# A change to a kernel

A Trainium2 kernel in raw Bass. Each change is traced through the code before it is run; then its result is given, and at the end why.

## The reference

~~~python
import numpy as np
import jax
import jax.numpy as jnp
def _softmax(x, axis=-1):
    return jax.nn.softmax(x, axis=axis)
def _gelu(x):
    return jax.nn.gelu(x, approximate=True)
def _silu(x):
    return jax.nn.silu(x)
def _sigmoid(x):
    return jax.nn.sigmoid(x)
def _layernorm(x, axis=-1, eps=1e-05):
    m = jnp.mean(x, axis=axis, keepdims=True)
    v = jnp.var(x, axis=axis, keepdims=True)
    return (x - m) / jnp.sqrt(v + eps)
def _scatter_add(tgt, idx, src, axis=0):
    return tgt.at[idx].add(src)
def _segment_sum(src, seg, n):
    return jax.ops.segment_sum(src, seg, n)
kernel_name = 'mk_adj_preln_d2_adj_r2_26a72e'
def setup_inputs(seed: int=0):
    np.random.seed(seed)
    _w = jnp.asarray
    def _rec_inputs():
        import jax
        import jax.numpy as jnp
        _gk = jax.random.key(seed)
        x = -0.000929 + 1 * jax.random.normal(jax.random.fold_in(_gk, 1), (8192, 128), jnp.float32)
        _a = jax.random.bernoulli(jax.random.fold_in(_gk, 2), 0.00195312, (8192, 8192))
        _a = jnp.logical_or(_a, jnp.swapaxes(_a, -1, -2))
        _a = jnp.logical_or(_a, jnp.eye(8192, dtype=bool))
        adj = _a.astype(jnp.int32)
        return (x, adj)
    x, adj = _rec_inputs()
    def _L0_gnn_setup():
        import jax, jax.numpy as jnp
        import numpy as np
        N = 4096
        IN = 128
        OUT = 128
        THR = 0.0001
        ALPHA = 0.2
        NEG = -1000000000.0
        key = jax.random.key(seed)
        k1, k2, k3, k4 = jax.random.split(key, 4)
        inp = jax.random.normal(k1, (N, IN), jnp.float32)
        W = jax.random.normal(k2, (IN, OUT), jnp.float32) * (1.414 * np.sqrt(2.0 / (IN + OUT)))
        a = jax.random.normal(k3, (2 * OUT, 1), jnp.float32) * (1.414 * np.sqrt(2.0 / (2 * OUT + 1)))
        adj = jax.random.randint(k4, (N, N), 0, 2, jnp.int32)
        return {'input': inp, 'W': W, 'a': a, 'adj': adj, 'M': N}
    _L0_gnn_all = _L0_gnn_setup()
    _L0_gnn_in = {k: v for k, v in _L0_gnn_all.items() if k in ('W', 'a')}
    del _L0_gnn_all
    def _L1_gnn_setup():
        import jax, jax.numpy as jnp
        import numpy as np
        ALPHA = 0.2
        NEG_INF = -9000000000000000.0
        key = jax.random.key(seed)
        k1, k2, k3, k4 = jax.random.split(key, 4)
        N, F_IN, F_OUT = (4096, 128, 128)
        h = jax.random.normal(k1, (N, F_IN), dtype=jnp.float32)
        adj = jax.random.randint(k2, (N, N), 0, 2, dtype=jnp.int32)
        W = jax.random.normal(k3, (F_IN, F_OUT), dtype=jnp.float32) * (1.414 / np.sqrt(F_IN))
        a = jax.random.normal(k4, (2 * F_OUT, 1), dtype=jnp.float32) * (1.414 / np.sqrt(2 * F_OUT))
        return {'h': h, 'adj': adj, 'W': W, 'a': a}
    _L1_gnn_all = _L1_gnn_setup()
    _L1_gnn_in = {k: v for k, v in _L1_gnn_all.items() if k in ('W', 'a')}
    del _L1_gnn_all
    return {'x': x, 'adj': adj, 'L0_gnn_W': _L0_gnn_in['W'], 'L0_gnn_a': _L0_gnn_in['a'], 'L1_gnn_W': _L1_gnn_in['W'], 'L1_gnn_a': _L1_gnn_in['a']}
def reference(x, adj, L0_gnn_W, L0_gnn_a, L1_gnn_W, L1_gnn_a):
    import jax
    import jax.numpy as jnp
    def _L0_gnn_ref(input, W, a, adj, M):
        import jax, jax.numpy as jnp
        import numpy as np
        N = 4096
        IN = 128
        OUT = 128
        THR = 0.0001
        ALPHA = 0.2
        NEG = -1000000000.0
        h = input @ W
        a_src = a[:OUT, 0]
        a_dst = a[OUT:, 0]
        e = jax.nn.leaky_relu((h[:M] @ a_src)[:, None] + (h @ a_dst)[None, :], negative_slope=ALPHA)
        valid = (adj[:M] > 0) & (h.sum(axis=1) != 0)[None, :]
        att = jax.nn.softmax(jnp.where(valid, e, NEG), axis=1)
        att = jnp.where(valid, att, 0.0)
        L = valid.sum(axis=1).astype(h.dtype)
        top = att.max(axis=1)
        attention = jnp.where(att >= THR, att, 0.0) * L[:, None]
        attention = jnp.where((top > THR)[:, None], attention, 0.0)
        h_prime = attention @ h
        return jax.nn.elu(h[:M] + h_prime)
    def _L1_gnn_ref(h, adj, W, a):
        import jax, jax.numpy as jnp
        import numpy as np
        ALPHA = 0.2
        NEG_INF = -9000000000000000.0
        Wh = h @ W
        F_out = W.shape[1]
        e_src = Wh @ a[:F_out, 0]
        e_dst = Wh @ a[F_out:, 0]
        e = jax.nn.leaky_relu(e_src[:, None] + e_dst[None, :], negative_slope=ALPHA)
        attention = jax.nn.softmax(jnp.where(adj > 0, e, NEG_INF), axis=1)
        h_prime = attention @ Wh
        return h_prime
    h = jnp.maximum(_layernorm(x, axis=-1), 0.0)
    x = x + _L0_gnn_ref(h, L0_gnn_W, L0_gnn_a, adj, 8192)
    h = jnp.maximum(_layernorm(x, axis=-1), 0.0)
    x = x + _L1_gnn_ref(h, adj, L1_gnn_W, L1_gnn_a)
    return x
_drawn_inputs = setup_inputs
def setup_inputs(seed=0):
    import zlib
    import numpy as np
    out = dict(_drawn_inputs(seed))
    spreads = {}
    factors = {'L1_gnn_a': 8.0}
    for name, (base, spread) in spreads.items():
        noise = np.random.default_rng([zlib.crc32(name.encode()), seed]).standard_normal(out[name].shape)
        drawn = base * np.exp(spread * noise) if base else spread * noise
        out[name] = jnp.asarray(drawn.astype(out[name].dtype))
    for name, factor in factors.items():
        out[name] = (out[name] * factor).astype(out[name].dtype)
    return out
~~~

## The kernel

This version passes the check below. Parts that the changes do not touch are left out, as marked.

~~~python
import math
from contextlib import ExitStack
import concourse.bass as bass
from concourse import mybir
ALU = mybir.AluOpType
ACT = mybir.ActivationFunctionType
AX = mybir.AxisListType
F32 = mybir.dt.float32
BF16 = mybir.dt.bfloat16
U8 = mybir.dt.uint8
U16 = mybir.dt.uint16
I32 = mybir.dt.int32
N = 8192
F = 128
P = 128
T = N // P
FZ = F + 1
HZ = F + 3
ALPHA = 0.2
# ... lines 20 to 24 left out
BP = P // 4
ADJS = 3
ACCS = 3
# ... lines 28 to 31 left out
QT = T // Q
QN = QT * P
XP = 8
XQ = 4
UN = 6
LEAD = 4
LOOPS = (T - LEAD) // UN
G = 8
GW = G * P
NG = T // G
BK = 4
HALVES = 2
COLS = 2
LC = N // BK // COLS
CT = T // COLS
SBT = 8
SUBS = CT // SBT
NSUB = T // SBT
PIECES = HALVES * BK * BK
ORDER = [3, 0, 1, 2, 4, 5, 6, 7]
KEPT = COLS * ORDER[0]
PASSES = list(range(NG * COLS)) + [KEPT + 1] + [COLS * g + c for g in ORDER[1:] for c in range(COLS)]
# ... lines 54 to 59 stand in the diff
HALF = 0.5
FAST_SPREAD = 85.0
REACH = 20.0
SHIFT = 30.0
MARGIN = 0.01
R_LIMIT = math.exp((1.0 - ALPHA) * REACH)
SMALL = 1e-30
NEVER = 1e30
def kernel_program(nc, x, adj, W0, a0, W1, a1, out):
# ... lines 69 to 74 left out
    def sem(name):
        if name not in sems:
            sems[name] = ctx.enter_context(nc.semaphore(name))
        return sems[name]
    with ctx:
# ... lines 80 to 83 left out
        r_row = part(N, N)
# ... lines 85 to 88 left out
        h_all = sb("h_all", [P, T, HZ])
        half_step = sb("half_step", [P, 1])
        piece_rows = sb("piece_rows", [P, T * BK * COLS], I32)
        ident = sb("ident", [P, P])
        ones = sb("ones", [P, P])
# ... lines 94 to 96 left out
        W_exts = [sb(f"W_ext{i}", [P, F + 4]) for i in range(2)]
# ... lines 98 to 102 left out
        extremes = sb("extremes", [P, 3])[:]
        extreme = sb("extreme", [P, 1])
        extreme_diag = sb("extreme_diag", [P, 3])
        z_sums = sb("z_sums", [P, XP])
        z_sum_all = sb("z_sum_all", [P, 1])[:]
        verdict = sb("verdict", [P, 1])
        sd_next = sb("sd_next", [P, T, 3])
# ... lines 110 to 115 left out
        sd_col = sb("sd_col", [P, T, 3])
        D_col = sb("D_col", [P, T])
        rho_col = sb("rho_col", [P, T])
        r_col = sb("r_col", [P, T])
# ... lines 120 to 123 left out
        lin = sb("lin", [P, T])
        top = sb("top", [P, 1])
        low = sb("low", [P, 1])
        base = sb("base", [P, 1])
        exp_bias = sb("exp_bias", [P, 3])
        flag = sb("flag", [P, 3])
# ... lines 130 to 137 left out
        scale = sb("scale", [P, UN])
# ... lines 139 to 145 left out
        psum = ps("psum", 8 * 512)
        def bank(i, banks=1):
            return psum[:, i * 512:(i + banks) * 512]
# ... lines 149 to 168 left out
        turned = sem("edges_turned")
        edges_stored = sem("edges_stored")
        adj_pieces = adj.rearrange("r (w n) -> (r w) n", n=LC)
        p = "p_"
# ... lines 173 to 179 stand in the diff
        Wa_done = sem(p + "Wa_done")
        W_ext_ready = sem(p + "W_ext_ready")
# ... lines 182 to 184 left out
        z_turned = [sem(p + f"z_turned{i}") for i in range(2)]
        zT_ready = [sem(p + f"zT_ready{i}") for i in range(2)]
        h_done = [sem(p + f"h_done{i}") for i in range(2)]
        h_kept = [sem(p + f"h_kept{i}") for i in range(2)]
        sd_kept = sem(p + "sd_kept")
        h1_stored = sem(p + "h1_stored")
        h1_loaded = sem(p + "h1_loaded")
        extremes_ready = sem(p + "extremes_ready")
# ... lines 193 to 209 stand in the diff
        D_set = sem(p + "D_set")
        first_loaded = sem(p + "first_loaded")
# ... lines 212 to 234 left out
        x_all = part(N, N).rearrange("p (t f) -> p t f", f=F)
# ... lines 236 to 241 left out
        zTs = [yy, ye]
        r_diag = hr
        xo = hr
        sds = [sd_col, sd_next]
        ref = base
        D_next, rho_next, r_next = [sd_col[:].rearrange("p t k -> p (t k)")[:, i * T:(i + 1) * T] for i in range(3)]
        D_inv = invalid
        no_edges = lin
        mean_cols = hr[:, 0:P]
        TP = T // XP
# ... lines 252 to 254 left out
            return ap.rearrange("(g p t) f -> g p t f", g=NG, p=P)[i]
        def quarters(ap, i):
# ... lines 257 to 274 stand in the diff
        def acc_tile(g, k):
            b = bank(g % 2 * (G // 2) + k // 2)
            return b[:, k % 2 * 256:k % 2 * 256 + FZ]
        def sums_of(g):
            four = bank(g % 2 * (G // 2), G // 2).rearrange("p (k c) -> p k c", c=256)
            return four[:, :, F]
        def counts_at(g):
# ... lines 282 to 289 stand in the diff
            h, k, a = r // (BK * BK), r // BK % BK, r % BK
            return g, c, h, k, a
# ... lines 292 to 313 left out
        def turn_edges(dve, turn, h, s):
            at = place(turn, s)
            if s == 0:
                dve.wait_ge(masked, turn * PIECES + (h + 1) * BK * BK)
            if at // SUBS in (KEPT + 1, KEPT + 2):
                dve.wait_ge(edges_stored, 16 * SUBS)
            nc.vector.transpose(edge_words[:, slot(at), h],
                                pack_words[h][:, s * SBT:(s + 1) * SBT])\
                .then_inc(turned, 1)
        def pool_fast(pool):
# ... lines 324 to 335 left out
            nc.gpsimd.memset(ident[:], 0.0).then_inc(ident_made, 1)
            pool.wait_ge(ident_made, 1)
            nc.gpsimd.affine_select(out=ident[:], in_=ident[:], compare_op=ALU.not_equal, fill=1.0,
# ... lines 339 to 356 stand in the diff
        def store_last(eng, half, which):
            eng.wait_ge(half_ready, half + 1)
            mine = slice(half * TP // 2, (half + 1) * TP // 2)
            for q, block in quarters(out, ORDER[NG - 1])[2 * which:2 * which + 2]:
                eng.dma_start(block[:, mine, :], tiles(xo)[q, mine]).then_inc(out_stored, 16)
        def sync_fast(sp):
            def load_weights(layer, W_in, a_in):
                sp.dma_start(W_exts[layer][:, 0:F], W_in).then_inc(w_loaded[layer], 16)
                sp.dma_start(a_threes[layer][:, 0:1], a_in[0:F, :]).then_inc(w_loaded[layer], 16)
                sp.dma_start(a_threes[layer][:, 1:2], a_in[F:2 * F, :]).then_inc(w_loaded[layer], 16)
# ... lines 367 to 384 left out
            def load_h1(i):
                if i == 0:
                    sp.wait_ge(h1_stored, 16 * READY)
                sp.wait_ge(summed, (NG - 1) * T + (i + 1) * TP)
                sp.dma_start(h_all[:, part_of(1, i), 0:F], h1_mid[i].rearrange("p (t f) -> p t f", f=F))\
                    .then_inc(first_loaded if i == 0 else h1_loaded, 16)
            def store_r(no, t0, t1):
                sp.wait_ge(rows_ready, no + 1)
                sp.dma_start(r_mid.rearrange("o (t p) -> (o t) p", p=P)[t0:t1], r_rows[0:t1 - t0, :]).then_inc(r_stored, 16)
                sp.wait_ge(r_stored, 16 * (no + 1))
# ... lines 395 to 405 stand in the diff
            load_r(1, slice(3 * GW, N))
            for g in range(1, NG - 1):
# ... lines 408 to 410 left out
                if g == KEPT // COLS - 1:
                    for s in range(SUBS):
# ... lines 413 to 419 stand in the diff
            sp.wait_ge(edges_stored, 16 * SUBS)
# ... lines 421 to 428 left out
            def store_out(g):
                sp.wait_ge(acc_read, NG + g + 1)
                for q, block in quarters(out, ORDER[g]):
                    sp.dma_start(block, tiles(xo)[q]).then_inc(out_stored, 16)
            def load_residual(g):
                if g >= 1:
# ... lines 435 to 441 stand in the diff
            for g in range(NG):
# ... lines 443 to 450 left out
        def scalar_fast(act):
            def deviation(layer, no, c):
                act.wait_ge(var_ready[layer], no + 1)
                nc.scalar.activation(std[:, c], var[:, c], ACT.Sqrt).then_inc(std_ready[layer], 1)
            def warm_up(i, function):
                nc.scalar.activation(warm[:, i:i + 1], ones[:, 0:1], function)
            def keep_first_zT(i):
# ... lines 458 to 464 stand in the diff
                    .then_inc(zT_ready[1], 1)
            def next_exps(t0, t1):
                d, c = sd_next[:, t0:t1, 1], slice(t0, t1)
                nc.scalar.activation(rho_next[:, c], d, ACT.Exp, scale=1.0 - ALPHA, bias=exp_bias[:, 1:2])
                nc.scalar.activation(r_next[:, c], sd_next[:, t0:t1, 0], ACT.Exp, scale=ALPHA - 1.0, bias=exp_bias[:, 1:2])\
# ... lines 470 to 476 stand in the diff
                    nc.scalar.activation(D_next[:, half_of(i, half)], ps[:, :, F + 1], ACT.Exp, scale=ALPHA,
                                         bias=exp_bias[:, 0:1]).then_inc(D_next_ready, 1)
            def keep_first_h():
                act.wait_ge(x_stored, 16)
# ... lines 481 to 490 stand in the diff
                if i < READY:
                    act.wait_ge(x_stored, 16 * (i + 1))
                for half in range(2):
                    keep_sd(i, half)
                    if i == READY:
                        act.wait_ge(summed, (NG - 1) * T + (READY + 1) * TP)
                    act.wait_ge(D_next_ready, 2 * i + half - 1)
# ... lines 498 to 504 stand in the diff
                next_exps(0 if i == 1 else i * TP, (i + 1) * TP)
            def set_D(t0, t1):
                nc.scalar.activation(h_all[:, t0:t1, F:FZ], D_next[:, t0:t1].rearrange("p (t o) -> p t o", o=1),
                                     ACT.Identity).then_inc(D_set, 1)
            def elu(g):
# ... lines 510 to 516 left out
                nc.scalar.activation(ye, ye, ACT.Exp, scale=-1.0).then_inc(y_exp_ready, 1)
            def make_hr(g):
# ... lines 519 to 521 left out
                for t in range(G):
                    b = g * G + t
# ... lines 524 to 543 stand in the diff
            for i in range(PIECES):
                if i == 6:
                    deviation(0, 1, slice(T // 2, T))
# ... lines 547 to 557 stand in the diff
                        deviation(1, s // COLS - 2, part_of(1, s // COLS - 2))
                    if s % COLS == 0 and s >= 4 and i == 29:
                        keep_zT(s // COLS - 2)
# ... lines 561 to 583 left out
        def tensor_fast(pe):
# ... lines 585 to 600 left out
            def turn_z(layer, i):
# ... lines 602 to 605 left out
                for t in range(TP):
                    last = nc.tensor.transpose(zT_ps(layer, i)[:, t * P:(t + 1) * P], z[:, t, :], ident[:])
                last.then_inc(z_turned[layer], 1)
            def products(layer, i):
                zT = zTs[i % 2] if layer == 0 else yy
                pe.wait_ge(zT_ready[layer], i + 1)
                for half in range(2):
                    if layer == 0 and i >= 1:
# ... lines 614 to 639 stand in the diff
                    if j == 0 and layer * NG + g >= 2:
                        pe.wait_ge(acc_read, layer * NG + g - 1)
                        pe.wait_ge(h_kept[1], 2 * (layer * NG + g - 1) if layer * NG + g <= NG + 1 else 2 * NG)
# ... lines 643 to 652 left out
                    for k in range(G):
                        last = nc.tensor.matmul(acc_tile(g, k), wTs[m % RING][:, k * P:(k + 1) * P], h_all[:, j, 0:FZ],
                                                start=(j == 0 and k % 2 == 0), stop=(j == T - 1), skip_group_check=True)
                    last.then_inc(summed, 1)
# ... lines 657 to 668 stand in the diff
                            products(1, g - 1)
                    elif g == 0:
# ... lines 671 to 674 left out
                        if j == 41:
                            pe.wait_ge(h_kept[1], 2 * NG)
                            pe.wait_ge(mean_ready, 1)
                            nc.tensor.matmul(mean_ps[:, 0:F], mean_cols, W_exts[1][:, 0:F], start=True, stop=True)\
                                .then_inc(mean_done, 1)
                            pe.wait_ge(risk_ready, 1)
# ... lines 681 to 690 stand in the diff
            join_Wa(0)
# ... lines 692 to 694 left out
            pe.wait_ge(W_ext_ready, 2)
# ... lines 696 to 705 stand in the diff
                sum_tiles(1, g)
            return read_path(pe)
        def vector_fast(dve):
            def link(ins):
                links[0] += 1
                ins.then_inc(chain, 1)
                dve.wait_ge(chain, links[0])
# ... lines 713 to 737 left out
            def normalise(layer, i, source, into, t0=0, t1=TP):
                for t in range(t0, t1):
                    b = i * TP + t
                    last = nc.vector.tensor_scalar(into[:, t, :], source[:, t, :], mean[:, b:b + 1],
                                                   rstd[:, b:b + 1], ALU.subtract, ALU.mult)
                if t1 == TP:
                    last.then_inc(z_ready[layer], 1)
# ... lines 745 to 770 stand in the diff
            def highest_and_lowest(d):
# ... lines 772 to 812 stand in the diff
                    dve.wait_ge(r_stored, 16 * no)
                nc.vector.tensor_copy(r_rows[0:rows, :], source[0:rows, 0:P]).then_inc(rows_ready, 1)
# ... lines 815 to 827 stand in the diff
                    nc.vector.tensor_copy(path[:], verdict[:]).then_inc(path_ready, 1)
# ... lines 829 to 936 left out
            reference_at = {12: 0, 19: 1, 26: 2}
            nc.vector.memset(half_step[:], -HALF)
            nc.vector.memset(a_threes[0][:, 2:3], 1.0)
            nc.vector.memset(a_threes[1][:, 2:3], 1.0)
            nc.vector.memset(ones[:], 1.0).then_inc(set_up, 1)
            link(nc.vector.memset(rows_of[:], 0.0))
            dve.wait_ge(ident_made, 2)
            link(nc.vector.tensor_reduce(one_each[:], ident[:].rearrange("p (b i) -> p i b", b=BK), AX.X, ALU.add))
            for a in range(BK):
                nc.vector.tensor_copy(rows_of[:, a, a * BP:(a + 1) * BP], one_each[:])
            keep_WT(0)
            for i in range(XP // 2):
                last = first_statistics(i)
# ... lines 950 to 959 left out
            variance(0, slice(T // 2, T))
            normalise(0, 2, x_part(2), x_part(2))
# ... lines 962 to 1010 stand in the diff
                    if j == 38:
                        nc.vector.tensor_reduce(quarter_counts[:], cnt[g % 2][:], AX.X, ALU.add).then_inc(quartered, 1)
                form_tiles(0, g, between)
            dve.wait_ge(r_loaded[2], 16)
            dve.wait_ge(next_ready, NG - 2)
            for g in range(NG):
                if g == READY:
                    dve.wait_ge(r_loaded[3], 16)
                def between(j):
                    if g == 0 and j in last_at:
                        finish_0(NG - 1, last_at[j])
                    if g == 0 and j == 36:
                        nc.vector.tensor_reduce(flag[:, 0:1], at_risk[:], AX.X, ALU.max).then_inc(risk_ready, 1)
                        dve.wait_ge(zT_ready[1], NG)
                        link(nc.vector.tensor_reduce(z_sum_all, z_sums[:], AX.X, ALU.add))
# ... lines 1026 to 1045 stand in the diff
                    if g >= 1 and j == 3:
                        finish_1(g - 1)
# ... lines 1048 to 1100 left out
            h_kept = sem(n + "h_kept")
            extremes_ready = sem(n + "extremes_ready")
            extremes_turned = sem(n + "extremes_turned")
            extreme_ready = sem(n + "extreme_ready")
            extreme_spread = sem(n + "extreme_spread")
            d_valid_ready = sem(n + "d_valid_ready")
            d_turned = sem(n + "d_turned")
            rows_ready = sem(n + "rows_ready")
# ... lines 1109 to 1132 left out
                def link(ins):
                    links[0] += 1
                    ins.then_inc(chain, 1)
                    dve.wait_ge(chain, links[0])
# ... lines 1137 to 1159 left out
                def normalise(q):
                    for t in range(q * QT, (q + 1) * QT):
                        last = nc.vector.tensor_scalar(hn[:, t, :], x_all[:, t, :], mean[:, t:t + 1],
                                                       rstd[:, t:t + 1], ALU.subtract, ALU.mult)
                    last.then_inc(hn_ready, 1)
# ... lines 1165 to 1266 left out
        def general_path(layer, x_in, x_to):
# ... lines 1268 to 1271 left out
            LK = 2 * NC
# ... lines 1273 to 1409 left out
                def link(ins, sm, it, per_step, value):
                    ins.then_inc(sm, 1)
                    wait(dve, sm, it, per_step, value)
# ... lines 1413 to 1594 left out
~~~

## The check

Each version is built for the chip and then run in the instruction-level simulator with its race detector on. The run must end, and the outputs must be finite and agree with the reference within bounds. A version can fail by a data race, a semaphore race, a deadlock, NaN or inf, wrong values, a read of memory that it has not written, or a refusal by the build. The simulator fills memory that was never written with NaN and refuses most reads of bytes that still belong to an earlier tile.

## Change 1, to the kernel above

~~~diff
--- before.py
+++ after.py
@@ -54,6 +54,7 @@
 NA = 6
 ER = 5
 RING = 4
+FIRST_R = 14
 FOLDS = 8
 READY = NG - 2
 CB = CH // P
@@ -173,7 +174,7 @@
         ident_made = sem(p + "ident_made")
         index_made = sem(p + "index_made")
         set_up = sem(p + "vector_set_up")
-        x_loaded = [sem(p + f"x_loaded{i}") for i in range(XP)]
+        x_loaded = [sem(p + f"x_loaded{i}") for i in range(XP // 2)]
         w_loaded = [sem(p + f"w_loaded{i}") for i in range(2)]
         W_turned = sem(p + "W_turned")
         WT_ready = sem(p + "WT_ready")
@@ -193,17 +194,16 @@
         extremes_turned = sem(p + "extremes_turned")
         extreme_ready = sem(p + "extreme_ready")
         extreme_spread = sem(p + "extreme_spread")
-        lin_ready = sem(p + "lin_ready")
         r_ready = sem(p + "r_ready")
         r_limited = sem(p + "r_limited")
         exps_ready = sem(p + "exps_ready")
         low_ready = sem(p + "low_ready")
-        diag_ready = sem(p + "diag_ready")
-        r_spread = sem(p + "r_spread")
+        low_known = sem(p + "low_known")
+        first_sd_kept = sem(p + "first_sd_kept")
         r_turned = sem(p + "r_turned")
         rows_ready = sem(p + "rows_ready")
         r_stored = sem(p + "r_stored")
-        r_loaded = [sem(p + f"r_loaded{i}") for i in range(4)]
+        r_loaded = [sem(p + f"r_loaded{i}") for i in range(5)]
         ref_ready = sem(p + "ref_ready")
         D_next_ready = sem(p + "D_next_ready")
         next_ready = sem(p + "next_ready")
@@ -257,18 +257,28 @@
             c, t = divmod(i * TP, CT)
             four = ap.rearrange("(c b t j) f -> c b j t f", c=COLS, b=BK, j=BP)
             return [(slice(b * BP, (b + 1) * BP), four[c, b, :, t:t + TP, :]) for b in range(BK)]
+        def eight_rows(pair, b):
+            c, q = divmod(2 * pair, XP // COLS)
+            parts = x.rearrange("(c b q m u) f -> c b m q (u f)", c=COLS, b=BK, q=XP // COLS, m=BP)
+            return parts[c, b, :, q:q + 2]
         def part_of(layer, i):
             return slice(i * TP, (i + 1) * TP)
         def zT_ps(layer, i):
             return bank(2 * (i % 2) if layer == 0 else 4 * (i % 2), 2)
-        def h_ps(layer, i, half):
-            b = 4 + 2 * half if layer == 0 else 4 * (i % 2) + 2 * (1 - half)
-            return bank(b, 2).rearrange("p (t c) -> p t c", c=256)[:, :, 0:HZ]
+        def h_ps(i, half):
+            return bank(4 * (i % 2) + 2 * (1 - half), 2).rearrange("p (t c) -> p t c", c=256)[:, :, 0:HZ]
+        def first_h_ps(half):
+            return bank(4 + 2 * half, 2).rearrange("p (a c) -> p a c", c=512)[:, :, 0:2 * HZ]
+        def turned_rows(i, b):
+            return zT_ps(0, i).rearrange("f (u b t j) -> f b t j u", u=TP, b=BK, t=TP)[:, b]
+        def ordered_rows(zT, b):
+            return zT.rearrange("f (t b j u) -> f b t j u", u=TP, b=BK, t=TP)[:, b]
         def half_of(i, half):
             return slice(i * TP + half * TP // 2, i * TP + (half + 1) * TP // 2)
-        r_ps = bank(4, 2)
         rT_ps = bank(6)
         spread_ps = bank(7)
+        first_spread_ps = bank(7)[:, 2 * HZ:512]
+        first_rT_ps = bank(6)[:, 2 * HZ:512]
         risk_ps = bank(6)
         spare_ps = bank(0)
         mean_ps = bank(7)
@@ -282,8 +292,7 @@
             return bank(g % 2 * (G // 2))[:, 160:160 + G]
         def r_of(layer, g):
             row = g if layer == 0 else ORDER[g]
-            r = r_ps if layer == 0 and g == 0 else r_row[:, row * GW:(row + 1) * GW]
-            return r.rearrange("p (k n) -> p k n", k=BK)
+            return r_row[:, row * GW:(row + 1) * GW].rearrange("p (k n) -> p k n", k=BK)
         def piece(n):
             g, c = divmod(PASSES[n // PIECES], COLS)
             r = n % PIECES
@@ -339,18 +348,16 @@
                                     base=0, pattern=[[-1, P]], channel_multiplier=1).then_inc(ident_made, 1)
             pool.wait_ge(ident_made, 2)
             indices(0, 0, G)
-            pool.wait_ge(x_loaded[XP // 2 - 1], 16 * BK)
             for n in range(len(PASSES) * PIECES):
                 load_piece(pool, n)
-                if n == 2:
-                    pool.wait_ge(x_loaded[XP - 1], 16 * BK)
                 if n == PIECES + PIECES // 2:
                     indices(0, G, CT)
                     indices(1, 0, CT)
             return read_path(pool)
-        def load_x(eng, i, which):
-            for q, block in quarters(x, i)[2 * which:2 * which + 2]:
-                eng.dma_start(x_all[q, part_of(0, i), :], block).then_inc(x_loaded[i], 16)
+        def load_x(eng, pair, which):
+            two = x_all[:, 2 * pair * TP:(2 * pair + 2) * TP, :].rearrange("p (i u) f -> p i (u f)", i=2)
+            for b in (2 * which, 2 * which + 1):
+                eng.dma_start(two[b * BP:(b + 1) * BP], eight_rows(pair, b)).then_inc(x_loaded[pair], 16)
         def read_path(eng):
             eng.wait_ge(path_ready, 1)
             return eng.value_load(path[0:1, 0:1], min_val=0, max_val=1)
@@ -395,11 +402,13 @@
             def load_r(i, c):
                 sp.dma_start(r_row[:, c], r_mid[:, c].partition_broadcast(P)).then_inc(r_loaded[i], 16)
             load_weights(0, W0, a0)
-            for i in range(XP):
-                load_x(sp, i, 0)
-                if i == 3:
-                    load_weights(1, W1, a1)
-            store_r(0, 0, T)
+            for pair in range(XP // 2):
+                load_x(sp, pair, 0)
+            load_weights(1, W1, a1)
+            sp.wait_ge(z_turned[0], 1)
+            store_r(0, 0, G)
+            load_r(4, slice(0, GW))
+            store_r(1, G, T)
             load_r(0, slice(GW, 3 * GW))
             load_xr(0)
             sp.wait_ge(formed, T // 2)
@@ -413,7 +422,7 @@
                         store_kept(s)
             load_h1(0)
             load_h1(1)
-            store_r(1, 0, READY * TP)
+            store_r(2, 0, READY * TP)
             load_r(2, slice(0, READY * GW))
             load_h1(2)
             load_h1(3)
@@ -435,7 +444,7 @@
                     sp.wait_ge(acc_read, NG + g)
                 sp.dma_start(tiles(xr), eight_of(x_mid, ORDER[g])).then_inc(res_loaded, 16)
             store_x(NG - 1)
-            store_r(2, READY * TP, T)
+            store_r(3, READY * TP, T)
             load_r(3, slice(READY * GW, N))
             sp.wait_ge(x_stored, 16 * NG)
             sp.wait_ge(z_turned[1], NG)
@@ -458,7 +467,9 @@
                 act.wait_ge(z_turned[0], i + 1)
                 if i >= 2:
                     act.wait_ge(h_done[0], 2 * (i - 1))
-                nc.scalar.activation(zTs[i % 2], zT_ps(0, i), ACT.Relu).then_inc(zT_ready[0], 1)
+                for b in range(BK):
+                    last = nc.scalar.activation(ordered_rows(zTs[i % 2], b), turned_rows(i, b), ACT.Relu)
+                last.then_inc(zT_ready[0], 1)
             def keep_zT(i):
                 act.wait_ge(z_turned[1], i + 1)
                 nc.scalar.activation(yy, zT_ps(1, i), ACT.Relu, accum_out=z_sums[:, i:i + 1])\
@@ -470,7 +481,7 @@
                     .then_inc(next_ready, 1)
             def keep_sd(i, half):
                 act.wait_ge(h_done[1], 2 * i + half + 1)
-                ps = h_ps(1, i, half)
+                ps = h_ps(i, half)
                 nc.scalar.activation(sd_next[:, half_of(i, half), :], ps[:, :, F:F + 3], ACT.Identity)\
                     .then_inc(sd_kept, 1)
                 if i >= 1:
@@ -481,10 +492,10 @@
                 for half in range(2):
                     keep_sd(0, half)
                     into = tiles(ye)[:, half * TP // 2:(half + 1) * TP // 2, :]
-                    nc.scalar.activation(into, h_ps(1, 0, half)[:, :, 0:F], ACT.Identity).then_inc(h_kept[1], 1)
+                    nc.scalar.activation(into, h_ps(0, half)[:, :, 0:F], ACT.Identity).then_inc(h_kept[1], 1)
             def keep_h(i):
                 if i == 1:
-                    act.wait_ge(ref_ready, 1)
+                    act.wait_ge(ref_ready, 2)
                     act.wait_ge(sd_kept, 2)
                     nc.scalar.activation(D_next[:, part_of(1, 0)], sd_next[:, part_of(1, 0), 1], ACT.Exp, scale=ALPHA,
                                          bias=exp_bias[:, 0:1])
@@ -498,7 +509,7 @@
                     for t in range(half * TP // 2, (half + 1) * TP // 2):
                         b = i * TP + t
                         into = tiles(ye)[:, t, :] if i < READY else h_all[:, b, 0:F]
-                        last = nc.scalar.activation(into, h_ps(1, i, half)[:, t - half * TP // 2, 0:F], ACT.Identity,
+                        last = nc.scalar.activation(into, h_ps(i, half)[:, t - half * TP // 2, 0:F], ACT.Identity,
                                                     scale=D_next[:, b:b + 1])
                     last.then_inc(h_kept[1], 1)
                 act.wait_ge(sd_kept, 2 * (i + 1))
@@ -524,20 +535,25 @@
                     last = nc.scalar.activation(tiles(hr)[:, t, :], h_all[:, b, 0:F], ACT.Identity,
                                                 scale=D_inv[:, b:b + 1])
                 last.then_inc(hr_ready, 1)
+            def first_r(t0, t1):
+                nc.scalar.activation(r_col[:, t0:t1], sd_col[:, t0:t1, 0], ACT.Exp, scale=ALPHA - 1.0,
+                                     bias=exp_bias[:, 1:2]).then_inc(r_ready, 1)
             def exps():
                 d = sd_col[:, :, 1]
-                act.wait_ge(lin_ready, 1)
-                nc.scalar.activation(r_col[:], lin[:], ACT.Exp, scale=ALPHA - 1.0).then_inc(r_ready, 1)
+                act.wait_ge(first_sd_kept, 2)
                 nc.scalar.activation(D_col[:], d, ACT.Exp, scale=ALPHA, bias=exp_bias[:, 0:1])
                 nc.scalar.activation(rho_col[:], d, ACT.Exp, scale=1.0 - ALPHA, bias=exp_bias[:, 1:2])\
                     .then_inc(exps_ready, 1)
-                nc.scalar.activation(D_inv[:], d, ACT.Exp, scale=-ALPHA, bias=exp_bias[:, 2:3])
+                first_r(G, T)
+            def low_exps():
+                nc.scalar.activation(D_inv[:], sd_col[:, :, 1], ACT.Exp, scale=-ALPHA, bias=exp_bias[:, 2:3])
+                act.wait_ge(low_known, 1)
                 nc.scalar.activation(low_exp[:, 0:1], low[:], ACT.Exp, scale=ALPHA, bias=exp_bias[:, 0:1])
                 nc.scalar.activation(low_exp[:, 1:2], low[:], ACT.Exp, scale=1.0 - ALPHA, bias=exp_bias[:, 1:2])\
                     .then_inc(low_ready, 1)
             zT_at = {3: 0, 4: 1, 7: 2, 8: 3}
-            for i in range(XP):
-                load_x(act, i, 1)
+            for pair in range(XP // 2):
+                load_x(act, pair, 1)
             act.wait_ge(set_up, 1)
             warm_up(0, ACT.Sqrt)
             deviation(0, 0, slice(0, T // 2))
@@ -547,11 +563,16 @@
                     warm_up(1, ACT.Exp)
                 if i in zT_at:
                     keep_first_zT(zT_at[i])
+                if i == FIRST_R:
+                    act.wait_ge(ref_ready, 1)
+                    first_r(0, G)
                 if i == PIECES - 2:
                     exps()
                 mask_piece(act, i)
             for s in range(1, NG * COLS + 1):
                 for i in range(PIECES):
+                    if s == COLS and i == 0:
+                        low_exps()
                     if s % COLS == 0 and i == 8:
                         make_hr(s // COLS - 1)
                     if s % COLS == 0 and s >= 4 and i == 18:
@@ -614,26 +635,23 @@
                         pe.wait_ge(h_kept[0], 2 * i - 1 + half)
                     for t in range(TP // 2):
                         b = half * TP // 2 + t
-                        last = nc.tensor.matmul(h_ps(layer, i, half)[:, t, :], zT[:, b * P:(b + 1) * P],
-                                                W_exts[layer][:, 0:HZ], start=True, stop=True)
+                        if layer == 0:
+                            into = first_h_ps(half)[:, t // 2, t % 2 * HZ:(t % 2 + 1) * HZ]
+                        else:
+                            into = h_ps(i, half)[:, t, :]
+                        last = nc.tensor.matmul(into, zT[:, b * P:(b + 1) * P], W_exts[layer][:, 0:HZ],
+                                                start=True, stop=True)
                     last.then_inc(h_done[layer], 1)
-            def turn_extremes(no):
+            def turn_extremes(no, into):
                 pe.wait_ge(extremes_ready, no + 1)
-                nc.tensor.transpose(spread_ps[0:3, 0:P], extremes, ident[:]).then_inc(extremes_turned, 1)
-            def spread_extremes(no):
+                nc.tensor.transpose(into[0:3, 0:P], extremes, ident[:]).then_inc(extremes_turned, 1)
+            def spread_extremes(no, into):
                 pe.wait_ge(extreme_ready, no + 1)
-                nc.tensor.matmul(spread_ps[:, P:P + 3], ones[0:3, :], extreme_diag[0:3, :], start=True, stop=True)\
+                nc.tensor.matmul(into[:, P:P + 3], ones[0:3, :], extreme_diag[0:3, :], start=True, stop=True)\
                     .then_inc(extreme_spread, 1)
-            def spread_r():
-                pe.wait_ge(diag_ready, 1)
-                for i in range(2):
-                    c = slice(i * 512, (i + 1) * 512)
-                    last = nc.tensor.matmul(r_ps[:, c], ones[:], r_diag[:, c], start=True, stop=True)
-                last.then_inc(r_spread, 1)
-                nc.tensor.transpose(rT_ps[0:T, 0:P], r_col[:], ident[:]).then_inc(r_turned, 1)
-            def turn_r(no, into, t0, t1):
-                pe.wait_ge(r_limited, no)
-                nc.tensor.transpose(into[0:t1 - t0, 0:P], r_next[:, t0:t1], ident[:]).then_inc(r_turned, 1)
+            def turn_r(no, source, into, t0, t1):
+                pe.wait_ge(r_limited, no + 1)
+                nc.tensor.transpose(into[0:t1 - t0, 0:P], source[:, t0:t1], ident[:]).then_inc(r_turned, 1)
             def sum_tiles(layer, g):
                 for j in range(T):
                     m = (layer * NG + g) * T + j
@@ -657,12 +675,18 @@
                     if layer == 0:
                         if j == 44:
                             join_counts(g)
+                        if g == 0 and j == 4:
+                            turn_r(1, r_col, rT_ps, G, T)
+                        if g == 0 and j == 12:
+                            turn_extremes(1, spread_ps)
+                        if g == 0 and j == 18:
+                            spread_extremes(1, spread_ps)
                         if g == 2 and j == 16:
-                            turn_extremes(1)
+                            turn_extremes(2, spread_ps)
                         if g == 2 and j == 22:
-                            spread_extremes(1)
+                            spread_extremes(2, spread_ps)
                         if g == NG - 1 and j == 14:
-                            turn_r(1, spare_ps, 0, READY * TP)
+                            turn_r(2, r_next, spare_ps, 0, READY * TP)
                         if g >= 1 and j == 49:
                             turn_z(1, g - 1)
                         if g >= 1 and j == 53:
@@ -681,10 +705,10 @@
                             nc.tensor.matmul(risk_ps[:, 0:1], ones[:], flag[:, 0:1], start=True, stop=True)\
                                 .then_inc(risk_spread, 1)
                         if j == 49:
-                            turn_extremes(2)
-                            turn_r(2, rT_ps[:, P:2 * P], READY * TP, T)
+                            turn_extremes(3, spread_ps)
+                            turn_r(3, r_next, rT_ps[:, P:2 * P], READY * TP, T)
                         if j == 54:
-                            spread_extremes(2)
+                            spread_extremes(3, spread_ps)
             pe.wait_ge(ident_made, 2)
             pe.wait_ge(set_up, 1)
             turn_W(0)
@@ -696,10 +720,13 @@
             for i in range(XP):
                 if i + 1 < XP:
                     turn_z(0, i + 1)
+                if i == 1:
+                    turn_extremes(0, first_spread_ps)
                 products(0, i)
-            turn_extremes(0)
-            spread_extremes(0)
-            spread_r()
+                if i == 1:
+                    spread_extremes(0, first_spread_ps)
+                if i == 3:
+                    turn_r(0, r_col, first_rT_ps, 0, G)
             for g in range(NG):
                 sum_tiles(0, g)
             for g in range(NG):
@@ -745,26 +772,32 @@
             def x_part(i):
                 return x_all[:, part_of(0, i), :]
             def first_statistics(i):
-                dve.wait_ge(x_loaded[i], 16 * BK)
+                dve.wait_ge(x_loaded[i // 2], 16 * BK)
                 return statistics(x_part(i), i)
             def keep_zT(i):
                 dve.wait_ge(z_turned[0], i + 1)
                 if i >= 2:
                     dve.wait_ge(h_done[0], 2 * (i - 1))
-                nc.vector.tensor_scalar(zTs[i % 2], zT_ps(0, i), 0.0, None, ALU.max).then_inc(zT_ready[0], 1)
+                for b in range(BK):
+                    last = nc.vector.tensor_scalar(ordered_rows(zTs[i % 2], b), turned_rows(i, b), 0.0, None, ALU.max)
+                last.then_inc(zT_ready[0], 1)
             def keep_h(i):
                 for half in range(2):
                     dve.wait_ge(h_done[0], 2 * i + half + 1)
-                    nc.vector.tensor_copy(h_all[:, half_of(i, half), :], h_ps(0, i, half)).then_inc(h_kept[0], 1)
-            def reduce_extremes(no):
+                    nc.vector.tensor_copy(h_all[:, half_of(i, half), :].rearrange("p (a t) c -> p a (t c)", a=2),
+                                          first_h_ps(half)).then_inc(h_kept[0], 1)
+            def keep_sd(t0, t1):
+                return nc.vector.tensor_copy(sd_col[:, t0:t1, :], h_all[:, t0:t1, F:F + 3])
+            def reduce_extremes(no, turned):
                 dve.wait_ge(extremes_turned, no + 1)
-                link(nc.vector.tensor_reduce(extreme[0:3, :], spread_ps[0:3, 0:P], AX.X, ALU.max))
+                link(nc.vector.tensor_reduce(extreme[0:3, :], turned[0:3, 0:P], AX.X, ALU.max))
                 nc.vector.tensor_scalar(extreme_diag[0:3, :], ident[0:3, 0:3], extreme[0:3, 0:1], None, ALU.mult)\
                     .then_inc(extreme_ready, 1)
-            def keep_extremes():
+            def keep_extremes(no):
+                dve.wait_ge(extreme_spread, no + 1)
                 nc.vector.tensor_copy(top[:], spread_ps[:, P:P + 1])
                 nc.vector.tensor_copy(flag[:, 1:2], spread_ps[:, P + 2:P + 3])
-                link(nc.vector.tensor_scalar(low[:], spread_ps[:, P + 1:P + 2], -1.0, None, ALU.mult))
+                return nc.vector.tensor_scalar(low[:], spread_ps[:, P + 1:P + 2], -1.0, None, ALU.mult)
             def shifts(of):
                 nc.vector.tensor_scalar(exp_bias[:, 0:1], of[:], -ALPHA, SHIFT, ALU.mult, ALU.add)
                 return nc.vector.tensor_scalar(exp_bias[:, 1:2], of[:], ALPHA - 1.0, None, ALU.mult)
@@ -772,41 +805,33 @@
                 nc.vector.tensor_reduce(extremes[:, 0:1], d, AX.X, ALU.max)
                 link(nc.vector.tensor_reduce(extremes[:, 1:2], d, AX.X, ALU.min))
                 return nc.vector.tensor_scalar(extremes[:, 1:2], extremes[:, 1:2], -1.0, None, ALU.mult)
-            def extreme_values():
-                d = sd_col[:, :, 1]
-                dve.wait_ge(h_kept[0], 2 * XP)
-                link(nc.vector.tensor_copy(sd_col[:], h_all[:, :, F:F + 3]))
+            def first_extremes():
                 link(nc.vector.tensor_scalar(invalid[:], sd_col[:, :, 2], 0.0, None, ALU.is_equal))
                 nc.vector.tensor_reduce(extremes[:, 2:3], invalid[:], AX.X, ALU.max)
-                highest_and_lowest(d).then_inc(extremes_ready, 1)
-                reduce_extremes(0)
-                dve.wait_ge(extreme_spread, 1)
-                keep_extremes()
-                shifts(top)
-                nc.vector.tensor_scalar(exp_bias[:, 2:3], top[:], ALPHA, -SHIFT, ALU.mult, ALU.add)
-                nc.vector.tensor_scalar(lin[:], sd_col[:, :, 0], top[:, 0:1], 0.0, ALU.add, ALU.max)\
-                    .then_inc(lin_ready, 1)
-            def find_reference(step):
+                highest_and_lowest(sd_col[:, :, 1]).then_inc(extremes_ready, 1)
+            def find_reference(layer, step):
+                spread = (first_spread_ps, spread_ps)[layer]
                 if step == 0:
-                    dve.wait_ge(sd_kept, 2)
-                    nc.vector.tensor_reduce(extremes[:, 0:1], sd_next[:, part_of(1, 0), 1], AX.X, ALU.max)\
+                    if layer == 0:
+                        dve.wait_ge(h_kept[0], 2)
+                        link(keep_sd(0, G))
+                    else:
+                        dve.wait_ge(sd_kept, 2)
+                    nc.vector.tensor_reduce(extremes[:, 0:1], sds[layer][:, part_of(1, 0), 1], AX.X, ALU.max)\
                         .then_inc(extremes_ready, 1)
                 elif step == 1:
-                    reduce_extremes(1)
+                    reduce_extremes(2 * layer, spread)
                 else:
-                    dve.wait_ge(extreme_spread, 2)
-                    link(nc.vector.tensor_copy(ref[:], spread_ps[:, P:P + 1]))
-                    dve.wait_ge(low_ready, 1)
+                    dve.wait_ge(extreme_spread, 2 * layer + 1)
+                    link(nc.vector.tensor_copy(ref[:], spread[:, P:P + 1]))
+                    if layer == 0:
+                        nc.vector.tensor_scalar(exp_bias[:, 2:3], ref[:], ALPHA, -SHIFT, ALU.mult, ALU.add)
+                    else:
+                        dve.wait_ge(low_ready, 1)
                     shifts(ref).then_inc(ref_ready, 1)
-            def limit_r(no, t0, t1):
-                dve.wait_ge(next_ready, no)
-                nc.vector.tensor_scalar(r_next[:, t0:t1], r_next[:, t0:t1], R_LIMIT, None, ALU.min).then_inc(r_limited, 1)
-            def diagonals():
-                dve.wait_ge(r_ready, 1)
-                nc.vector.tensor_tensor(r_diag.rearrange("p (t m) -> p t m", m=P),
-                                        ident[:].rearrange("p (o m) -> p o m", o=1).to_broadcast([P, G, P]),
-                                        r_col[:, 0:G].rearrange("p (t o) -> p t o", o=1).to_broadcast([P, G, P]),
-                                        ALU.mult).then_inc(diag_ready, 1)
+            def limit_r(source, sm, count, t0, t1):
+                dve.wait_ge(sm, count)
+                nc.vector.tensor_scalar(source[:, t0:t1], source[:, t0:t1], R_LIMIT, None, ALU.min).then_inc(r_limited, 1)
             def keep_rows(no, source, rows):
                 dve.wait_ge(r_turned, no + 1)
                 if no >= 1:
@@ -815,13 +840,11 @@
             def judge(layer):
                 link(nc.vector.tensor_tensor(flag[:, 2:3], top[:], low[:], ALU.subtract))
                 link(nc.vector.tensor_scalar(flag[:, 2:3], flag[:, 2:3], FAST_SPREAD, None, ALU.is_gt))
-                if layer == 0:
-                    link(nc.vector.tensor_tensor(verdict[:], flag[:, 2:3], flag[:, 1:2], ALU.max))
-                else:
-                    link(nc.vector.tensor_tensor(verdict[:], verdict[:], flag[:, 2:3], ALU.max))
-                    link(nc.vector.tensor_tensor(flag[:, 2:3], top[:], ref[:], ALU.subtract))
-                    link(nc.vector.tensor_scalar(flag[:, 2:3], flag[:, 2:3], REACH, None, ALU.is_gt))
-                    link(nc.vector.tensor_tensor(verdict[:], verdict[:], flag[:, 2:3], ALU.max))
+                link(nc.vector.tensor_tensor(verdict[:], flag[:, 2:3], flag[:, 1:2] if layer == 0 else verdict[:], ALU.max))
+                link(nc.vector.tensor_tensor(flag[:, 2:3], top[:], ref[:], ALU.subtract))
+                link(nc.vector.tensor_scalar(flag[:, 2:3], flag[:, 2:3], REACH, None, ALU.is_gt))
+                link(nc.vector.tensor_tensor(verdict[:], verdict[:], flag[:, 2:3], ALU.max))
+                if layer == 1:
                     dve.wait_ge(risk_spread, 1)
                     link(nc.vector.tensor_scalar(flag[:, 1:2], risk_ps[:, 0:1], 0.0, None, ALU.is_gt))
                     link(nc.vector.tensor_tensor(verdict[:], verdict[:], flag[:, 1:2], ALU.max))
@@ -962,49 +985,64 @@
             normalise(0, 3, x_part(3), x_part(3))
             inverse(0, 1, slice(T // 2, T))
             keep_h(0)
+            find_reference(0, 0)
+            normalise(0, 4, x_part(4), x_part(4))
+            find_reference(0, 1)
             keep_h(1)
-            normalise(0, 4, x_part(4), x_part(4))
+            normalise(0, 5, x_part(5), x_part(5))
+            find_reference(0, 2)
             keep_h(2)
-            normalise(0, 5, x_part(5), x_part(5))
-            keep_h(3)
             dve.wait_ge(zT_ready[0], 4)
             keep_zT(4)
             normalise(0, 6, x_part(6), x_part(6))
+            limit_r(r_col, r_ready, 1, 0, G)
+            keep_h(3)
             keep_zT(5)
             normalise(0, 7, x_part(7), x_part(7))
+            keep_rows(0, first_rT_ps, G)
             keep_h(4)
             keep_zT(6)
+            turn_edges(dve, 0, 0, 0)
+            turn_edges(dve, 0, 0, 1)
             keep_h(5)
             keep_zT(7)
-            for s in range(SUBS):
-                turn_edges(dve, 0, 0, s)
+            turn_edges(dve, 0, 0, 2)
+            turn_edges(dve, 0, 0, 3)
             keep_h(6)
             keep_h(7)
-            extreme_values()
-            diagonals()
+            dve.wait_ge(h_kept[0], 2 * XP)
+            keep_sd(G, T).then_inc(first_sd_kept, 2)
             dve.wait_ge(exps_ready, 1)
             fold(0)
             turn_edges(dve, 0, 1, 0)
-            dve.wait_ge(r_spread, 1)
+            dve.wait_ge(r_loaded[4], 16)
             for g in range(NG):
                 if g in (1, 3):
                     dve.wait_ge(r_loaded[g // 2], 16)
                 def between(j):
                     fold_next(g, j)
-                    if g == 0 and j == 0:
-                        keep_rows(0, rT_ps, T)
-                    if g == 0 and j == 2:
+                    if g == 0 and j == 1:
+                        limit_r(r_col, r_ready, 2, G, T)
+                    if g == 0 and j == 8:
+                        keep_rows(1, rT_ps, T - G)
+                    if g == 0 and j == 9:
+                        first_extremes()
+                    if g == 0 and j == 15:
+                        reduce_extremes(1, spread_ps)
+                    if g == 0 and j == 21:
+                        keep_extremes(1).then_inc(low_known, 1)
+                        dve.wait_ge(low_known, 1)
                         judge(0)
                     if g == 0 and j in turn_late:
                         turn_edges(dve, 0, *turn_late[j])
                     if g >= 1 and j in finish_at:
                         finish_0(g - 1, finish_at[j])
                     if g == 2 and j in reference_at:
-                        find_reference(reference_at[j])
+                        find_reference(1, reference_at[j])
                     if g == NG - 1 and j == 11:
-                        limit_r(READY - 1, 0, READY * TP)
+                        limit_r(r_next, next_ready, READY - 1, 0, READY * TP)
                     if g == NG - 1 and j == 18:
-                        keep_rows(1, spare_ps, READY * TP)
+                        keep_rows(2, spare_ps, READY * TP)
                     if g == NG - 1 and j == 40:
                         fold_first_part()
                     turn_next(0, g, j)
@@ -1026,20 +1064,19 @@
                         nc.vector.tensor_scalar(mean_cols, ones[:], z_sum_all, 1.0 / N, ALU.mult, ALU.mult)\
                             .then_inc(mean_ready, 1)
                     if g == 0 and j == 40:
-                        limit_r(NG - 1, READY * TP, T)
+                        limit_r(r_next, next_ready, NG - 1, READY * TP, T)
                     if g == 0 and j == 46:
                         dve.wait_ge(mean_done, 1)
                         nc.vector.tensor_copy(mean_row[:], mean_ps[:, 0:F])
                         dve.wait_ge(sd_kept, 2 * NG)
                         highest_and_lowest(sd_next[:, :, 1]).then_inc(extremes_ready, 1)
                     if g == 0 and j == 53:
-                        reduce_extremes(2)
+                        reduce_extremes(3, spread_ps)
                     if g == 0 and j == 54:
                         dve.wait_ge(risk_spread, 1)
-                        keep_rows(2, rT_ps[:, P:2 * P], T - READY * TP)
+                        keep_rows(3, rT_ps[:, P:2 * P], T - READY * TP)
                     if g == 0 and j == 58:
-                        dve.wait_ge(extreme_spread, 3)
-                        keep_extremes()
+                        link(keep_extremes(3))
                         judge(1)
                     if g == 0 and j == (NG - 1) * TP - 1:
                         dve.wait_ge(next_ready, NG - 1)
~~~

### Trace

1. The diff in order.
 - `FIRST_R = 14` is added. `x_loaded` shrinks from 8 to 4 semaphores. `lin_ready`, `diag_ready` and `r_spread` go; `low_known`, `first_sd_kept` and `r_loaded[4]` arrive.
 - `eight_rows`, `turned_rows` and `ordered_rows` bring in a new row order for x. `first_h_ps` packs two 131-column tiles per bank in banks 4-7. `first_spread_ps` is bank 7 from column 262, and `first_rT_ps` is bank 6 from column 262.
 - `r_of` always reads `r_row`. Pool loses its x waits. SP stores r in four parts.
 - ACT: four activations per zT, `first_r`, and `low_exps` at pass 2.
 - PE: extremes and r transposes move into the first products loop and into group 0.
 - DVE: `find_reference(0, ...)`, `keep_sd`, `limit_r` on `r_col`, `first_extremes`, a new `judge`.

2. Row order. Is h still in its old order? `eight_rows` puts row c·4096+b·1024+q·256+m·8+u at partition 32b+m, column 32c+8q+u. `turn_z` leaves it in PSUM column u·128+32b+m. `turned_rows` splits m = 4t+j, and `ordered_rows` writes column t·128+32b+8j+u. The row inside the 256 is 32t+8j+u, so tile t and partition 32b+(8j+u) are the old layout. Each operand has three free dimensions, within the four-dimensional layout. The order closes.

3. x semaphores. SP and ACT each send two of the four blocks of a pair, +16 each: 64, matching `16 * BK`. `first_statistics(7)` waits on `x_loaded[3]`. No index passes 3.

4. Does `load_r(4, slice(0, GW))` overwrite x? `r_row` and `x_all` are both `part(N, N)`. The first 1024 columns hold part 0, last read by `turn_z(0, 0)`, and `sp.wait_ge(z_turned[0], 1)` precedes the load. `load_r(0)` follows `r_stored` 32, hence `rows_ready` 2, hence the PE transpose at group 0, j 4, behind every `turn_z(0, ...)`. Both overlays close.

5. Deadlock in the prologue. ACT fills zT 0 to 3 at pieces 3, 4, 7 and 8, then waits for `ref_ready` at 14. That needs DVE through `keep_h(1)` and PE's extremes at i=1, which need only zT 0 and 1. DVE's wait for `zT_ready` 4 is met at piece 8. `limit_r` waits for `r_ready` 1 from piece 14; PE's `turn_r(0)` then waits for `r_limited` 1, after `products(0, 3)`. `keep_zT(5)` needs `turn_z(0, 5)` at i=4, which PE reaches. No cycle is found.

6. Group 0. DVE j 1 limits, PE j 4 turns, DVE j 8 keeps rows. Extremes: DVE j 9, PE 12, DVE 15, PE 18, DVE 21. Each gap is at least as long as the direction requires with a ring of four. Counts: extremes 0 to 3, r 0 to 3, `ref_ready` 1 then 2. `keep_sd(G, T).then_inc(first_sd_kept, 2)` is met by `wait_ge(first_sd_kept, 2)`; it is the only increment. The Trainium skill gives compute increments as 1, but nothing printed shows a refusal of 2.

7. `D_inv` is `invalid`. `low_exps` writes it before `act.wait_ge(low_known, 1)`, while DVE writes and reads `invalid` in `first_extremes` at j 9. What orders them? ACT has by then masked all of pass 1, whose second half reuses `pack_words[1]`, read by the late turns of turn 0. Both the reuse wait in `mask_piece` and the `turn_late` columns are left out, so this stays undecided.

8. Bank 7 in the prologue. What separates PE from DVE there? At i=1 PE runs `turn_extremes(0, first_spread_ps)` and then `products(0, 1)`. Its half 1 waits only `h_kept[0]` >= 2·1-1+1 = 2, already met by `keep_h(0)`, and tiles t=2 and 3 write bank 7, columns 0 to 261. DVE meanwhile passes `extremes_turned` 1 and runs `tensor_reduce(extreme[0:3, :], turned[0:3, 0:P])` on bank 7, columns 262 to 389, in the first quadrant. No semaphore runs from that read to those matmuls, nor from those matmuls to the read. The bytes are disjoint, but bank and quadrant are the same.

9. The same place one step later. `spread_extremes(0)` waits `extreme_ready` 1 and writes bank 7, columns 390 to 392. DVE's `keep_h(1)` half 1 waits `h_done` 4, given before the spread matmul, and copies bank 7. Unordered again. Then `keep_h(1)` raises `h_kept` to 4, which releases half 1 of `products(0, 2)` into bank 7, while `find_reference(0, 2)` still has `spread[:, P:P + 1]` to read there, after `normalise(0, 5)`. Unordered a third time.

10. Bank 6. `turn_r(0)` writes it after `r_limited` 1. DVE's next instruction group, `keep_h(3)`, reads bank 6 in its half 1 on `h_done` 8, which precedes the transpose. After `h_kept` 8, half 1 of `products(0, 4)` may write bank 6 while `keep_rows(0, first_rT_ps, G)` reads it. Two more pairs.

11. Is disjointness of columns enough? The Trainium skill's PSUM page says the guard is by bank and quadrant, not by address: a TensorE write with a VectorE read of one bank and quadrant collides even at disjoint columns. The old layout kept h in banks 4-7, the spread transpose only after all products, and r in banks of its own. A checker that works by bytes, or by actual overlap in time, would not object: `normalise(0, 4)` and `normalise(0, 5)` put some distance between several of these accesses.

12. Numerics. `r_col` is now clipped at `R_LIMIT`, about e^16, and `judge(0)` sends a `top` more than `REACH` above `ref` away from the fast path. `exp_bias` is rewritten in group 2 only after `low_ready`. Nothing wrong in value is seen.

13. Weighing. Row order, overlays, counts and progress close. The `D_inv` order rests on unprinted lines. The printed lines leave PE writes and DVE reads in banks 6 and 7 without order at five places, the first at `reduce_extremes(0, first_spread_ps)` against `products(0, 1)`. The forecast is a PSUM bank conflict reported as a race, with real doubt about whether the check works by bank or by byte.

Verdict before the run: it fails with a data race (chance of passing: 48 in 100).

### Result

The version produced NaN or inf.

~~~text
NonfiniteError: psum has 256 nan elements, 66.66666666666666%
~~~

## Trying a fix

The message counts 256 NaN elements in psum, 66.67 percent, so the tensor checked has 384 elements: the 3 by 128 of `into[0:3, 0:P]` in `turn_extremes`. It names no instruction. Change 1 runs `turn_extremes(0, first_spread_ps)` after `find_reference(0, 0)`, which writes only `extremes[:, 0:1]`. Columns 1 and 2 are first written by `first_extremes` in group 0 at j 9, so two rows of 128 come out NaN. The old first transpose followed `extreme_values`, which wrote all three columns. One repair is to give all of `extremes` finite values before that transpose. A `memset` ahead of the one that raises `set_up` does so without changing any shape or count. Later transposes find every column written, so no other printed place needs it.

~~~diff
--- before.py
+++ after.py
@@ -960,4 +960,5 @@
             reference_at = {12: 0, 19: 1, 26: 2}
             nc.vector.memset(half_step[:], -HALF)
+            nc.vector.memset(extremes, 0.0)
             nc.vector.memset(a_threes[0][:, 2:3], 1.0)
             nc.vector.memset(a_threes[1][:, 2:3], 1.0)
~~~

The zeros are written before the reduction into column 0, and linked instructions lie between them, so the first transpose reads finite values. Only row 0 feeds `ref`; the two zero rows are not read in that round. No count or allocation changes. The risk is a second fault hidden so far: the unordered accesses to banks 6 and 7 of steps 8 to 10, or `D_inv` over `invalid` of step 7. That leaves passing somewhat likelier than not. Chance of passing: 66 in 100.

The patched version failed with a data race.

~~~text
PsumBankConflict: PSUM bank conflict (core 0): DVE READ(psum) and the earlier PE WRITE(psum) both use PSUM bank 7, partitions 0-31, and nothing orders them: the earlier instruction is PE instruction #45 and engine DVE is only synchronized with PE instructions through #37. Two engines may not access one 2048-byte PSUM bank within the same 32-partition quadrant at the same time, reads included and whether or not their bytes overlap (here partitions 0-127 on PE and 0-2 on DVE): the bank is one single-ported RAM per partition and the hardware does not arbitrate. On trn2 the NEFF runs to completion and NRT reports TRAINIUM_NC_ERROR_TYPE_PSUM_COLLISION (NRT_EXEC_COMPLETED_WITH_ERR, code 1004), a colliding read can return corrupted data and a colliding Activation or DVE write is mostly dropped; measured for every pairing of a PE write, an Activation read or write and a DVE read or write in one block, clean across quadrants and across banks. Order the two with a semaphore wait, or put them on different banks. (neuron-cc's scheduler fences such pairs, in a pass concourse does not run; Tile se
~~~

### A second try, on top of the first

The first try cured its fault: the NaN is gone and a fault it hid shows, foreseen in steps 8 to 10. The message, cut at its end, names a DVE read on partitions 0-2 and PE write #45 in bank 7, with DVE synchronized through #37. Counting back puts #45 at the last matmul of `products(0, 1)` and #37 at the extremes transpose, so the read is that of `reduce_extremes`. A repair needs both side writes before the products of their round, behind DVE's earlier reads, and both side reads between that round's `h_done` and the `h_kept` that frees the bank. `extreme_ready`, `r_limited`, `h_done` and `h_kept` supply this once the calls move. The `D_inv` write of step 7 likewise needs `low_known` first.

~~~diff
--- before.py
+++ after.py
@@ -547,6 +547,6 @@
                 first_r(G, T)
             def low_exps():
+                act.wait_ge(low_known, 1)
                 nc.scalar.activation(D_inv[:], sd_col[:, :, 1], ACT.Exp, scale=-ALPHA, bias=exp_bias[:, 2:3])
-                act.wait_ge(low_known, 1)
                 nc.scalar.activation(low_exp[:, 0:1], low[:], ACT.Exp, scale=ALPHA, bias=exp_bias[:, 0:1])
                 nc.scalar.activation(low_exp[:, 1:2], low[:], ACT.Exp, scale=1.0 - ALPHA, bias=exp_bias[:, 1:2])\
@@ -723,9 +723,8 @@
                 if i == 1:
                     turn_extremes(0, first_spread_ps)
-                products(0, i)
-                if i == 1:
                     spread_extremes(0, first_spread_ps)
                 if i == 3:
                     turn_r(0, r_col, first_rT_ps, 0, G)
+                products(0, i)
             for g in range(NG):
                 sum_tiles(0, g)
@@ -990,7 +989,8 @@
             normalise(0, 4, x_part(4), x_part(4))
             find_reference(0, 1)
+            dve.wait_ge(h_done[0], 4)
+            find_reference(0, 2)
             keep_h(1)
             normalise(0, 5, x_part(5), x_part(5))
-            find_reference(0, 2)
             keep_h(2)
             dve.wait_ge(zT_ready[0], 4)
@@ -998,8 +998,9 @@
             normalise(0, 6, x_part(6), x_part(6))
             limit_r(r_col, r_ready, 1, 0, G)
+            dve.wait_ge(h_done[0], 8)
+            keep_rows(0, first_rT_ps, G)
             keep_h(3)
             keep_zT(5)
             normalise(0, 7, x_part(7), x_part(7))
-            keep_rows(0, first_rT_ps, G)
             keep_h(4)
             keep_zT(6)
~~~

Every PE write and DVE read of banks 6 and 7 in the first products loop is now ordered both ways. The new risk is deadlock. `spread_extremes` needs only `normalise(0, 4)` and the first reduction; `turn_r(0)` needs `limit_r`, hence zT 4 and `h_done` 6, both given before it. ACT already waited for `low_known` one instruction later. What may still fail is left-out code: an overlay of `r_rows`, or an order in group 0 not yet reached. Chance of passing: 72 in 100.

The patched version passed the check.

The run confirms that zeros, the new order in banks 6 and 7 and the earlier `low_known` wait together pass the check; it was not run on a chip. The patch cures both faults, but `products(0, 1)` now waits behind `extreme_ready` and `products(0, 3)` behind `r_limited`, an overlap given up. No run tested the `D_inv` hunk alone; its need rests on left-out lines. The first forecast's zero rows "not read in that round" is false: `turned[0:3, 0:P]` reads them. The second try's "A repair needs" is too strict: the message also allows different banks.

## Why change 1 failed

Two rules decide the case. The first comes from the check, which fills unwritten memory with NaN: a full-width transpose whose result is then read whole needs every column written, even one whose result is discarded after that read. In the passing kernel `extreme_values` filled all three columns before the first transpose, and the later column-0-only write of layer 1 met old finite values.

The second is the bank and quadrant rule of the Trainium skill's PSUM page: a PE write and a DVE read of one bank and quadrant need an order between them even at disjoint columns. Before the change the extremes and r transposes came after all products of layer 0, and `extreme_values` waited for `h_kept[0]` to reach `2 * XP` first, so no such pair could meet.

On a chip the columns hold stale bytes. If the maxima taken over them are finite, `extreme_diag` multiplies these by the zeros of `ident` and column 0 stays right; if a maximum comes out NaN or inf, the product with 0 is NaN and, summed by the matmul over `ones[0:3, :]`, reaches `ref`. Harm therefore depends on leftovers; not run.

The trace in hindsight. Step 6 counted `extremes` transposes 0 to 3, and steps 8 and 9 followed transpose 0, but none asked who writes the three columns it reads. Step 12 then said "Nothing wrong in value is seen", which the NaN shows to be false. Step 11 is wrong that the old layout kept "r in banks of its own": `r_ps` was banks 4 and 5 and `rT_ps` bank 6, which h also used; the order after all products kept them apart.

Steps 8 to 10 hold on recount. The NaN hid them; with it gone, the check reported the first pair of step 8, which also answers the doubt of steps 11 and 13: it works by bank and quadrant, not by byte. The other pairs of steps 9 and 10 were not reported one by one. The patched version orders them too, with the side writes ahead of `products(0, 1)` and `products(0, 3)` and the reads between `h_done` and `h_kept`.

Step 7's open `D_inv` question is closed in the patched version, where `act.wait_ge(low_known, 1)` comes before the `D_inv` write. Whether the left-out lines already ordered it is not shown.

To carry over. When a change moves the first full-width read of a small shared buffer ahead of some of its writers, list the writer of every column before that read, including columns whose results are discarded. When it also places small results in a PSUM bank that is still in use, order every two accesses there by different engines, by bank and quadrant, since one reported fault can hide the next.
